# A change to a kernel

A Trainium2 kernel in raw Bass. Each change is traced through the code before it is run; then its result is given, and at the end why.

## The inputs

From the reference program:

~~~python
kernel_name = 'mk_adaln_attn_ffn_d1_seqx_r4_553b1d'
~~~

The reference program's inputs, by name, type and shape:

~~~text
x: float32 [8, 512, 256]
cond_1024: float32 [8, 256]
L0_cond_Wx: float32 [256, 256]
L0_cond_Wh: float32 [256, 256]
L0_cond_b: float32 [256]
L0_attn_A_log: float32 [64]
L0_attn_D: float32 [256]
L0_attn_C_re: float32 [256, 64]
L0_attn_C_im: float32 [256, 64]
L0_attn_log_dt: float32 [256]
L0_cond2_W_f: float32 [256, 256]
L0_cond2_b_f: float32 [256]
L0_cond2_W_i: float32 [256, 256]
L0_cond2_b_i: float32 [256]
L0_cond2_W_h: float32 [256, 256]
L0_cond2_b_h: float32 [256]
L0_ffn_router_w: float32 [256, 16]
L0_ffn_router_b: float32 [16]
L0_ffn_w_gate: float32 [16, 256, 352]
L0_ffn_w_up: float32 [16, 256, 352]
L0_ffn_w_down: float32 [16, 352, 256]
L0_ffn_sw_gate: float32 [256, 352]
L0_ffn_sw_up: float32 [256, 352]
L0_ffn_sw_down: float32 [352, 256]
~~~

## The kernel

This version passes the check below. Parts that the changes do not touch are left out, as marked.

~~~python
from contextlib import ExitStack
import concourse.bass as bass
from concourse import mybir
F32 = mybir.dt.float32
I32 = mybir.dt.int32
BF16 = mybir.dt.bfloat16
F32R = mybir.dt.float32r
ACT = mybir.ActivationFunctionType
ALU = mybir.AluOpType
AX = mybir.AxisListType
P = 128
B, S, D = 8, 512, 256
C = D // P
TB = S // P
# ... lines 15 to 19 left out
G = 8
# ... lines 21 to 36 left out
EW = 2 * C * F + 3 * D
N = B * S
PIECES = NE
EPS = 1e-8
# ... lines 41 to 44 left out
def build(nc, x_tok, x_steps, h0_rec, h0_gate, wx_d, wh_d, b_rec_d, a_bc_d, a_q_d, dt_bc_d, dt_q_d, c_q_d, d_k_d,
# ... lines 46 to 49 left out
    with ExitStack() as ctx:
        def sb(name, shape, dt=F32):
            return ctx.enter_context(nc.sbuf_tensor(name, shape, dt))
        def sem(name):
            return ctx.enter_context(nc.semaphore(name))
# ... lines 55 to 57 left out
        h0g = sb("h0g", [P, C, B])
# ... lines 59 to 66 left out
        gb = sb("gb", [P, 3, C])
# ... lines 68 to 70 left out
        consts = sb("consts", [P, 8])
# ... lines 72 to 76 left out
        sw_hi = sb("sw_hi", [P, EW], F32R)
# ... lines 78 to 86 left out
        gw = shared.enter_context(nc.sbuf_tensor("gw", [P, 3, C, D], F32))
        big = shared.enter_context(nc.sbuf_tensor("big", [P, R * D], F32))
        uT = big[:, :].rearrange("p (k t b) -> p k t b", k=C, b=B)
        hidT = big[:, :].rearrange("p (c r t) -> p c r t", c=C, t=P)
# ... lines 91 to 93 left out
        mid = shared.enter_context(nc.sbuf_tensor("mid", [P, R * D], F32))
        x1T = mid[:, :].rearrange("p (c r t) -> p c r t", c=C, t=P)
        blank = mid[:, 0:CT * DX].rearrange("p (t d) -> p t d", t=CT)
        arena = shared.enter_context(nc.sbuf_tensor("arena", [P, 11776], F32))
        def part(at, shape):
            n = 1
            for s in shape:
                n *= s
            v = arena[:, at:at + n]
            if len(shape) == 2:
                return v.rearrange("p (a b) -> p a b", a=shape[0])
            if len(shape) == 3:
                return v.rearrange("p (a b c) -> p a b c", a=shape[0], b=shape[1])
            if len(shape) == 4:
                return v.rearrange("p (a b c d) -> p a b c d", a=shape[0], b=shape[1], c=shape[2])
            return v
        tp = part(0, [2, CG, J, P + NST])
        qx = part(6144, [2, CG * NH, P])
        ust = part(8192, [2, CG, J, R])
        stt = part(9216, [2, CG * NH, R])
        xc = part(9728, [2, CG * NH, R])
        ysb = part(10240, [2, CG, P])
        kqx = part(10240, [KG * NH, P])
# ... lines 117 to 123 stand in the diff
        wt = part(7808, [2, R])
        lgT = part(8000, [2, 512])
        sw = part(9100, [EW])
        sact3 = mid[:, 6416:7952].rearrange("p (f t) -> p f t", f=3)
        ssil = part(8000, [2, 512])
# ... lines 129 to 138 left out
        def place(name, shape, dt=F32R):
            return taken.enter_context(nc.sbuf_tensor(name, shape, dt))
# ... lines 141 to 175 left out
            return i + z, 1 - z
        gate_of = lambda w: w[:, 0:C * F].rearrange("p (c f) -> p c f", c=C)
        up_of = lambda w: w[:, C * F:2 * C * F].rearrange("p (c f) -> p c f", c=C)
        down_of = lambda w: w[:, 2 * C * F:EW].rearrange("p (f d) -> p f d", f=3)
        swg, swu, swd = gate_of(sw), up_of(sw), down_of(sw)
# ... lines 181 to 193 stand in the diff
        s_kst = sem("s_kst")
        s_late = sem("s_late")
        s_t0 = [sem("s_t00"), sem("s_t01")]
        s_yst = [sem("s_yst0"), sem("s_yst1")]
        s_ewg = [sem("s_ewg0"), sem("s_ewg1")]
        s_ewd = [sem("s_ewd0"), sem("s_ewd1")]
        s_xg = [sem("s_xg0"), sem("s_xg1")]
        block = ctx.enter_context(nc.Block())
        first = ((wx, wx_d), (tri, tri_d), (brow, b_rec_d), (wh, wh_d), (h0r, h0_rec))
        loads = ((a_q, a_q_d), (dt_q, dt_q_d), (a_bc, a_bc_d),
                 (dt_bc, dt_bc_d), (c_q, c_q_d), (d_k, d_k_d), (consts, consts_d), (iota_t, iota_t_d), (rows_to, rows_to_d))
# ... lines 205 to 210 stand in the diff
        def sums_at(group, t):
            return ps[:, 2 * group + t % 2, t // 2 * W:(t // 2 + 1) * W]
        def u_out(engine, copy, half, done):
            for n in range(half, 2 * C * TB, 2):
                tb, k, bq = n // (2 * C), n // 2 % C, n % 2
                engine.wait_ge(s_utr, n + 1)
                for j in range(J):
                    last = copy(u_tok[:, Q * k:Q * k + Q, j, :].rearrange("p g (b t) -> p g b t", t=TB)[:, :, 4 * bq:4 * bq + 4, tb],
# ... lines 219 to 221 left out
        def _(sp):
# ... lines 223 to 228 left out
            sp.wait_ge(s_zero, 1)
# ... lines 230 to 232 left out
            def ahead(i, z):
                sp.wait_ge(s_xdone, 2 * i + z + 1)
                sp.dma_start(xst[:, z], x_steps[bass.ds(2 * i + 2 + z, 1)].rearrange("o p k t b -> (o p) k t b")).then_inc(s_xs[z], 16)
            def kernel_home(i):
                sp.wait_ge(s_kev, i + 1)
                for j in range(KG):
                    sp.dma_start(kv[j, :, bass.ds(i, 1)].rearrange("c q t -> (c q) t"), ksb[Q * j:Q * j + J]).then_inc(s_kst, 16)
            sp.wait_ge(s_blank, 1)
            with sp.Fori(0, PIECES) as i:
                ahead(i, 0)
                sp.dma_start(xtok[:, bass.ds(i * (R // PIECES), R // PIECES)], x_tok[:, bass.ds(i * (R // PIECES), R // PIECES)]).then_inc(s_x, 16)
                ahead(i, 1)
                sp.dma_start(slots_in[bass.ds(i * CAP, CAP)].rearrange("(p t) d -> p (t d)", p=P), blank.rearrange("p t d -> p (t d)")).then_inc(s_zf, 16)
# ... lines 246 to 251 left out
            kt = bass.AP(k_pad.tensor, 1, [[1, P], [2 * P * NG, J], [2 * P, NG], [1, P]])
            def toeplitz(z, chunk):
                for g in range(CG):
                    sp.dma_start(tp[:, z, g, :, 0:P], kt[:, :, bass.ds(chunk * CG + g, 1), :].rearrange("p j o t -> p j (o t)")).then_inc(s_t0[z], 16)
            sp.wait_ge(s_kst, 16 + 16 * KG * PIECES + 16 * KG)
            with sp.Fori(PIECES + 1, PIECES + 1 + CG) as i:
                for z in range(2):
                    ahead(i, z)
                    sp.dma_start(tp[:, z, bass.ds(i - PIECES - 1, 1), :, 0:P].rearrange("p o j t -> p (o j) t"),
                                 kt[:, :, bass.ds(i + (z * CG - PIECES - 1), 1), :].rearrange("p j o t -> p j (o t)")).then_inc(s_t0[z], 16)
                kernel_home(i)
            with sp.Fori(PIECES + 1 + CG, IT) as i:
# ... lines 264 to 267 left out
            with sp.Fori(1, NCH // 2) as i:
# ... lines 269 to 272 left out
            sp.dma_start(swg, sh_gate).then_inc(s_sw, 16)
            sp.dma_start(swu, sh_up).then_inc(s_sw, 16)
            sp.dma_start(swd, sh_down).then_inc(s_sw, 16)
            def gate_up_weights(z, e):
                sp.dma_start(gate_of(ew[:, z]), ex_gate[bass.ds(e, 1)].rearrange("o p c f -> (o p) c f")).then_inc(s_ewg[z], 16)
                sp.dma_start(up_of(ew[:, z]), ex_up[bass.ds(e, 1)].rearrange("o p c f -> (o p) c f")).then_inc(s_ewg[z], 16)
            def down_weights(z, e):
                sp.dma_start(down_of(ew[:, z]), ex_down[bass.ds(e, 1)].rearrange("o p c f -> (o p) c f")).then_inc(s_ewd[z], 16)
            def inputs(z, e):
                sp.dma_start(xg[:, z], slots_in[bass.ds(e * CAP, CAP)].rearrange("(t p) d -> p t d", p=P)).then_inc(s_xg[z], 16)
            sp.wait_ge(s_idx, 1)
# ... lines 284 to 286 left out
            def first_sum(b):
                sp.wait_ge(s_sacc, b + 1)
                sp.dma_start(home[:, TB * b:TB * b + TB], xtok[:, TB * b:TB * b + TB]).then_inc(s_out, 16)
# ... lines 290 to 296 left out
            with sp.Fori(0, NE // 2 - 1) as i:
# ... lines 298 to 309 left out
        def _(pool):
            pool.memset(zero[:], 0.0).then_inc(s_zero, 1)
            pool.memset(blank, 0.0).then_inc(s_rows, 1)
            def decay_args(z, chunk, done):
                d = dta_q[:, bass.ds(CG * chunk, CG), :].rearrange("p g h -> p (g h)")
                pool.tensor_tensor(qx[:, z], d.unsqueeze(2).to_broadcast([P, CG * NH, P]), iota_t[:].unsqueeze(1).to_broadcast([P, CG * NH, P]), ALU.mult).then_inc(done, 1)
            def kernel_args(i):
                d = dta_q[:, bass.ds(KG * i, KG), :].rearrange("p g h -> p (g h)")
                pool.tensor_tensor(kqx, d.unsqueeze(2).to_broadcast([P, KG * NH, P]), iota_t[:].unsqueeze(1).to_broadcast([P, KG * NH, P]), ALU.mult).then_inc(s_kq, 1)
            def power_args(z, chunk):
                pool.tensor_tensor(tp[:, z, :, :, P:P + NST].rearrange("p g j n -> p (g j) n"), dt_bc[:, bass.ds(CG * chunk, CG), :].rearrange("p g j -> p (g j)").unsqueeze(2).to_broadcast([P, CG * J, NST]),
                                   a_bc[:].unsqueeze(1).to_broadcast([P, CG * J, NST]), ALU.mult).then_inc(s_pa, 1)
# ... lines 322 to 331 left out
            zeros = zero[:, 0:C * G * B].rearrange("p (k t b) -> p k t b", k=C, b=B)
            def keep(i, half):
                group = hring[:, G * half:G * half + G][:, ::-1].rearrange("p t k b -> p k t b")
                pool.wait_ge(s_zero, 1)
                pool.wait_ge(s_h, 4 * G * i + 2 * G * half + 2 * G + 2)
                pool.tensor_tensor(uT[:, :, bass.ds(i * (-2 * G) + (S - G - G * half), G), :], group, zeros, ALU.add).then_inc(s_hist, 1)
            with pool.Fori(0, IT) as i:
                keep(i, 0)
                pool.wait_ge(s_zero, 1)
# ... lines 341 to 343 left out
            def conv_args(s, z):
                pool.wait_ge(s_zero, 1)
                pool.wait_ge(s_tmm, s + 1)
                power_args(z, s + 2)
                pool.wait_ge(s_zero, 1)
                pool.wait_ge(s_qmm, 2 * s + 2)
                decay_args(z, s + 2, s_qa)
# ... lines 351 to 391 stand in the diff
                    pool.tensor_tensor(xtok[:, 4 * b:4 * b + 4, c * P:(c + 1) * P], xtok[:, 4 * b:4 * b + 4, c * P:(c + 1) * P],
                                       hid_tok[:, 4 * b:4 * b + 4, c * P:(c + 1) * P], ALU.add).then_inc(s_hadd, 1)
            def early_products(b):
                for f, (f0, fw) in enumerate(FT):
                    pool.wait_ge(s_ssil, 3 * b + f + 1)
                    if b >= 1:
                        pool.wait_ge(s_sdn, b)
                    pool.tensor_tensor(sact3[0:fw, f], early_sil[0:fw, f], early_up[0:fw, f], ALU.mult).then_inc(s_sact, 1)
# ... lines 400 to 406 stand in the diff
                add_hidden(b)
            pool.wait_ge(s_zf, 16 * NE)
            pool.wait_ge(s_idx, 1)
            pool.wait_ge(s_wt, 1)
            pool.tensor_copy(hid_tok[:, :, D], rows_to[:, 0:R])
            for k in range(K):
# ... lines 413 to 416 left out
                for r in range(R):
                    pool.indirect_dma_start(out=slots_in[:, :], out_offset=bass.IndirectOffsetOnAxis(ap=idx[:, k, r:r + 1], axis=0),
                                            in_=hid_tok[:, r, :], in_offset=None, bounds_check=NE * CAP - 1, oob_is_err=False).then_inc(s_sc, 16)
            def rows_of(i, z):
# ... lines 421 to 423 left out
                pool.wait_ge(s_zero, 1)
                pool.tensor_copy(share[:, z], xg[:, z, :, D + 1])
                pool.tensor_copy(dest[:, z], xg[:, z, :, D]).then_inc(s_dest, 1)
            def results_home(i, z):
# ... lines 428 to 430 left out
                for t in range(CT):
                    pool.wait_ge(s_eev, 10 * i + 5 * z + t + 1)
                    pool.wait_ge(s_zero, 1)
                    pool.indirect_dma_start(out=out[:, :], out_offset=bass.IndirectOffsetOnAxis(ap=dest[:, z, t:t + 1], axis=0),
                                            in_=yo[:, z, t], in_offset=None, bounds_check=N + CAP - 1, oob_is_err=True, compute_op=ALU.add).then_inc(s_yst[z], 16)
# ... lines 436 to 443 left out
        def _(pe):
            pe.wait_ge(s_ps0, 1)
            pe.wait_ge(s_zero, 1)
# ... lines 447 to 495 left out
            with pe.Fori(0, IT) as i:
# ... lines 497 to 502 left out
            for tb in range(TB):
# ... lines 504 to 511 left out
            def own_block(s, z, wait):
# ... lines 513 to 515 left out
                for g in range(CG):
                    if wait and g % 2 == 0:
# ... lines 518 to 539 left out
            def by_time(s, z, wait):
                pe.wait_ge(s_y, 2 * s + 2)
                if wait:
# ... lines 543 to 556 left out
            with pe.Fori(2, NCH // 2) as i:
                for z in range(2):
                    own_block(2 * i + z, z, True)
                    carried(2 * i + z - 1, 1 - z)
                    by_time(2 * i + z - 2, z, True)
            carried(NCH - 1, 1)
            by_time(NCH - 2, 0, True)
# ... lines 564 to 571 stand in the diff
                        last = nc.tensor.transpose(ps[:, 6 + c, tb * P:(tb + 1) * P], xtok[:, 4 * b + tb, c * P:(c + 1) * P], ident[:])
                    last.then_inc(s_x1tr, 1)
# ... lines 574 to 603 stand in the diff
                if b >= EARLY and f == 0:
                    pe.wait_ge(s_swlo, 1)
                    pe.wait_ge(s_shlo, b - EARLY + 1)
                for of, bank in zip((gate_of, up_of), shared_banks(3 * b + f)):
                    for c in range(C):
                        parts = ((sw_hi, sh_hi), (sw_hi, sh_lo), (sw_lo, sh_hi)) if b >= EARLY else ((sw, None),)
                        for p, (w, h) in enumerate(parts):
                            v = h[b % 2][:, c] if h else hidT[:, c, 4 * b:4 * b + 4, :].rearrange("p r t -> p (r t)")
                            last = nc.tensor.matmul(ps[0:fw, bank, :], of(w)[:, c, f0:f0 + fw], v, start=c == 0 and p == 0, stop=c == C - 1 and p == len(parts) - 1)
                last.then_inc(s_smm, 1)
            def shared_down(b):
# ... lines 615 to 619 left out
                    pe.wait_ge(s_sacc, b)
                parts = ((sact_hi, sw_hi), (sact_hi, sw_lo), (sact_lo, sw_hi)) if b >= EARLY else ((sact3, sw),)
                for tb in range(TB):
                    for f, (f0, fw) in enumerate(FT):
                        for p, (a, w) in enumerate(parts):
# ... lines 625 to 634 stand in the diff
                    last = nc.tensor.matmul(ps[Q * (b % J):Q * (b % J) + NE, 4 + b // J, :].rearrange("p (r t) -> p r t", r=TB), rw[:, c], hidT[:, c, 4 * b:4 * b + 4, :],
                                            start=c == 0, stop=c == C - 1, tile_position=(0, Q * (b % J)))
                return last
            for b in range(B - 2):
                logits(b)
            hid_turned(B - 2)
            pe.wait_ge(s_hid, 2 * B)
            for b in range(B - 2, B):
                last = logits(b)
            last.then_inc(s_lg, 1)
            pe.wait_ge(s_lge, 1)
            pe.wait_ge(s_ssil, 1)
            for q in range(2):
                for tb in range(TB):
                    last = nc.tensor.transpose(ps[:, 2 * q, tb * P:(tb + 1) * P], lgT[:, q, tb * P:(tb + 1) * P], ident[:])
            last.then_inc(s_ltr, 1)
            hid_turned(B - 1)
# ... lines 652 to 661 left out
            def shared_next(b, f):
                nf = 3 * b + f
                if nf == 3:
                    pe.wait_ge(s_z, 1)
                elif nf - 2 < 3 * EARLY:
# ... lines 667 to 670 left out
            for b in range(B):
# ... lines 672 to 674 left out
                if b == 1:
                    pe.wait_ge(s_cnt, 1)
                    pe.wait_ge(s_hev, 2 * B)
                    for h in range(2):
                        last = nc.tensor.matmul(ps[:, 6 + h, :], tri[:, h], rt[:, 9], start=True, stop=True)
                    last.then_inc(s_rank, 1)
# ... lines 681 to 685 left out
            def gate_up(i, z, first):
                pe.wait_ge(s_xev, 6 * i + 3 * z + 3)
                pe.wait_ge(s_wlg, 2 * i + z + 1)
                for m in range(6):
# ... lines 690 to 693 left out
                    for h, of in enumerate((gate_of, up_of)):
                        for c in range(C):
                            for p, (w, v) in enumerate(((ew_hi[:, z], xgT_hi), (ew_hi[:, z], xgT_lo), (ew_lo[z], xgT_hi))):
# ... lines 697 to 699 left out
            def down(i, z, first, turn=None):
                pe.wait_ge(s_wld, 2 * i + z + 1)
                for t in range(CT):
# ... lines 703 to 705 left out
                    for f, (f0, fw) in enumerate(FT):
                        for p, (a, w) in enumerate(((eact_hi[z], ew_hi[:, z]), (eact_hi[z], ew_lo[z]), (eact_lo[z], ew_hi[:, z]))):
# ... lines 708 to 722 left out
            with pe.Fori(1, NE // 2 - 1) as i:
# ... lines 724 to 729 left out
        def _(act):
            act.preload_act_table(ACT.Tanh)
            act.wait_ge(s_const, LOADED)
            nc.scalar.activation(a_bc[:], a_bc[:], ACT.Exp).then_inc(s_dtm, 1)
            nc.scalar.activation(a_q[:], a_q[:], ACT.Exp).then_inc(s_dtm, 1)
            nc.scalar.activation(dt_bc[:], dt_bc[:], ACT.Exp).then_inc(s_dtm, 1)
            nc.scalar.activation(dt_q[:], dt_q[:], ACT.Exp).then_inc(s_dtm, 1)
            act.wait_ge(s_dta, 1)
            nc.scalar.activation(lam[:], dta_q[:, 0:NG], ACT.Exp, scale=-float(P)).then_inc(s_lam, 1)
            def steps(i):
                for n in range(2 * G):
# ... lines 741 to 745 left out
                    if 2 <= n < 2 + KG * NH:
                        if n == 2:
                            act.wait_ge(s_kq, i + 1)
                        last = nc.scalar.activation(kqx[:, n - 2], kqx[:, n - 2], ACT.Exp, scale=-1.0)
                        if n == 1 + KG * NH:
                            last.then_inc(s_kqe, 1)
            with act.Fori(0, IT) as i:
                steps(i)
            def powers(s, z):
                act.wait_ge(s_pa, s + 1)
                nc.scalar.activation(tp[:, z, :, :, P:P + NST], tp[:, z, :, :, P:P + NST], ACT.Exp, scale=consts[:, 4:5]).then_inc(s_pe, 1)
            def decays(s, z):
                act.wait_ge(s_qa, s + 1)
                nc.scalar.activation(qx[:, z], qx[:, z], ACT.Exp, scale=-1.0).then_inc(s_qe, 1)
            powers(0, 0)
            u_out(act, lambda to, v: nc.scalar.activation(to, v, ACT.Copy), 1, s_uea)
# ... lines 762 to 764 left out
            def sums_out(s, z, hb, wait):
                if wait and hb == 0:
                    act.wait_ge(s_ytr, s - 1)
                act.wait_ge(s_qmm, 2 * s + hb + 1)
                nc.scalar.activation(ysb[:, z, 2 * hb:2 * hb + 2], ps[:, 2 * z + hb, 0:2 * (P + NST)].rearrange("p (g t) -> p g t", g=2)[:, :, 0:P], ACT.Copy).then_inc(s_y, 1)
# ... lines 770 to 774 left out
            with act.Fori(1, NCH // 2 - 1) as i:
# ... lines 776 to 781 left out
                for hb in range(2):
                    sums_out(NCH - 2 + z, z, hb, True)
            act.preload_act_table(ACT.Sigmoid)
            def x1_out(b):
                for c in range(C):
# ... lines 787 to 798 stand in the diff
                    act.wait_ge(s_htr, 2 * b + c + 1)
# ... lines 800 to 821 stand in the diff
                gate, up = shared_banks(nf)
                if nf >= 3 * EARLY:
                    if nf >= 3 * EARLY + 2:
                        act.wait_ge(s_salo, nf - 3 * EARLY - 1)
                    nc.scalar.activation(ssil[0:fw, nf % 2], ps[0:fw, gate, :], ACT.Silu).then_inc(s_ssil, 1)
# ... lines 827 to 830 left out
                nc.scalar.activation(early_up[0:fw, nf % 3], ps[0:fw, up, :], ACT.Copy).then_inc(s_ssil, 1)
            for nf in range(2):
                shared_silu(nf)
            hid_out(B - 2)
            act.wait_ge(s_lg, 1)
            act.wait_ge(s_hid, 2 * B)
            nc.scalar.activation(lgT, ps[:, 4:6, :], ACT.Copy).then_inc(s_lge, 1)
            hid_out(B - 1)
            act.wait_ge(s_z, 1)
            nc.scalar.activation(rt[:, 1], rt[:, 1], ACT.Exp).then_inc(s_e, 1)
            act.preload_act_table(ACT.Silu)
            def gate_up_hi(i, z, part):
                if part == 0:
                    act.wait_ge(s_ewg[z], 32 * i + 32)
                at = (gate_of, up_of)[part]
                last = nc.scalar.activation(at(ew_hi[:, z]), at(ew[:, z]), ACT.Copy)
                if part == 1:
                    last.then_inc(s_whg, 1)
            def down_hi(i, z, wait):
                act.wait_ge(s_ewd[z], 16 * i + 16)
                if wait:
                    act.wait_ge(s_edn, 10 * i + 5 * z - 5)
                nc.scalar.activation(down_of(ew_hi[:, z]), down_of(ew[:, z]), ACT.Copy).then_inc(s_whd, 1)
            def inputs_hi(i, z, units):
                for u in units:
# ... lines 856 to 858 left out
                    if u < 2:
                        ins = nc.scalar.activation(xgT_hi[:, u, 0:n * P], ps[:, bank, 0:n * P], ACT.Copy)
                    else:
                        ins = nc.scalar.activation(xgT_hi[:, :, t * P:(t + 1) * P], ps[:, bank, at * P:(at + n) * P].rearrange("p (c t) -> p c t", c=C), ACT.Copy)
                    ins.then_inc(s_xhi, 1)
            def results_out(i, z, wait, turn=None):
                act.wait_ge(s_dest, 2 * i + z + 1)
                for t in range(CT):
                    act.wait_ge(s_edn, 10 * i + 5 * z + t + 1)
                    if wait and t == 0:
                        act.wait_ge(s_yst[z], 16 * CT * i)
                    nc.scalar.activation(yo[:, z, t], ps[:, 4 + (z + t) % 2, 0:D], ACT.Copy, scale=share[:, z, t:t + 1]).then_inc(s_eev, 1)
                    if turn is not None and t == 2:
                        inputs_hi(*turn, (2,))
            def expert(i, z, first, second, third, more):
                def product_hi(m):
# ... lines 875 to 877 left out
                    nc.scalar.activation(eact_hi[z][0:fw, f, hf * HALF:(hf + 1) * HALF], eprod[0:fw, m % 2], ACT.Copy).then_inc(s_ehi, 1)
# ... lines 879 to 897 left out
            def shared_hidden_hi(b):
                if b == EARLY + 1:
                    act.wait_ge(s_sact, 3 * EARLY)
                nc.scalar.activation(sh_hi[b % 2][:], hidT[:, :, 4 * b:4 * b + 4, :].rearrange("p c r t -> p c (r t)"), ACT.Copy).then_inc(s_shhi, 1)
            def shared_product_hi(nf):
# ... lines 903 to 907 left out
                nc.scalar.activation(sact_hi[0:fw, f], ssil[0:fw, nf % 2], ACT.Copy).then_inc(s_sahi, 1)
# ... lines 909 to 934 left out
        def _(dve):
            chain = [0]
            def link(ins):
                ins.then_inc(s_c, 1)
                chain[0] = chain[0] + 1
                dve.wait_ge(s_c, chain[0])
# ... lines 941 to 946 left out
            nc.vector.tensor_tensor(dta_q[:], dt_q[:].unsqueeze(2).to_broadcast([P, NG + KG, NH]), a_q[:].unsqueeze(1).to_broadcast([P, NG + KG, NH]), ALU.mult).then_inc(s_dta, 1)
            def kernel_states(i):
                c = c_q[:, bass.ds(KG * i, KG), :].rearrange("p g h -> p (g h)")
                nc.vector.tensor_tensor(cblk.rearrange("p g h j -> p (g h) j"), c.unsqueeze(2).to_broadcast([P, KG * NH, J]), consts[:, 0:J].unsqueeze(1).to_broadcast([P, KG * NH, J]), ALU.mult).then_inc(s_kc, 1)
            def kernel_out(i):
                dve.wait_ge(s_kmm, i + 1)
                dve.wait_ge(s_kst, 16 * KG * i + 16)
                nc.vector.tensor_scalar(ksb[:, 1:P], ps[:, 4, 1:P], 1.0, None, ALU.mult)
                nc.vector.tensor_tensor(ksb[:, 0:1], ps[:, 4, 0:1], d_k[:, bass.ds(i, 1)], ALU.add).then_inc(s_kev, 1)
# ... lines 956 to 967 left out
            with dve.Fori(0, IT) as i:
                steps(i)
            u_out(dve, lambda to, v: nc.vector.tensor_copy(to, v), 0, s_uev)
            def states(z, chunk):
                nc.vector.tensor_scalar(ust[:, z].rearrange("p g j r -> p (g j r)"), u_tok[:, bass.ds(CG * chunk, CG)].rearrange("p g j r -> p (g j r)"), 1.0, None, ALU.mult).then_inc(s_ust, 1)
            def carry(chunk, z):
# ... lines 974 to 977 left out
                link(last)
                sv = stt[:, z].rearrange("p n (b t) -> p n b t", t=TB)
                lv = lam[:, bass.ds(CG * chunk, CG), :].rearrange("p g h -> p (g h)").unsqueeze(2).to_broadcast([P, CG * NH, B])
                for tb in range(1, TB - 1):
                    link(nc.vector.tensor_tensor(ctmp, sv[:, :, :, tb - 1], lv, ALU.mult))
                    link(nc.vector.tensor_tensor(sv[:, :, :, tb], sv[:, :, :, tb], ctmp, ALU.add))
                cv = c_q[:, bass.ds(CG * chunk, CG), :].rearrange("p g h -> p (g h)").unsqueeze(2).unsqueeze(3).to_broadcast([P, CG * NH, B, TB - 1])
                nc.vector.tensor_tensor(xc[:, z].rearrange("p n (b t) -> p n b t", t=TB)[:, :, :, 1:TB], sv[:, :, :, 0:TB - 1], cv, ALU.mult).then_inc(s_xc, 1)
            def add_x(chunk, z):
                dve.wait_ge(s_ytr, chunk + 1)
                for j in range(J):
                    xv = xtok[:, :, bass.ds(NG * j + CG * chunk, CG)].rearrange("p r g -> p g r")
                    last = nc.vector.tensor_tensor(xv, ps[:, 4 + z, :].rearrange("p (g j r) -> p j g r", g=CG, j=J)[:, j], xv, ALU.add)
# ... lines 991 to 995 left out
            base = chain[0]
# ... lines 997 to 1001 left out
            assert chain[0] == base + 2 * PER
            with dve.Fori(1, NCH // 2 - 1) as i:
                chain[0] = i * (2 * PER) + base
# ... lines 1005 to 1008 left out
            chain[0] = base + PER * (NCH - 2)
            for z in range(2):
                carry(NCH - 2 + z, z)
                add_x(NCH - 4 + z, z)
# ... lines 1013 to 1047 stand in the diff
                    dve.wait_ge(s_hadd, 2 * b + 2)
                else:
                    dve.wait_ge(s_hadd2, b - HADD + 1)
                for q in range(2):
                    last = nc.vector.tensor_tensor(xtok[:, 4 * b + 2 * q:4 * b + 2 * q + 2, :], ps[:, 4 + q, :].rearrange("p (r d) -> p r d", r=2), xtok[:, 4 * b + 2 * q:4 * b + 2 * q + 2, :], ALU.add)
                last.then_inc(s_sacc, 1)
            def shared_hidden_lo(b):
                dve.wait_ge(s_shhi, b - EARLY + 1)
                nc.vector.tensor_tensor(sh_lo[b % 2][:], hidT[:, :, 4 * b:4 * b + 4, :].rearrange("p c r t -> p c (r t)"), sh_hi[b % 2][:].bitcast(F32), ALU.subtract).then_inc(s_shlo, 1)
# ... lines 1057 to 1060 left out
            dve.wait_ge(s_ltr, 1)
            for q in range(2):
                for tb in range(TB):
                    last = nc.vector.tensor_tensor(v(0).rearrange("p (b t) e -> p b t e", t=TB)[:, J * q:J * q + J, tb], ps[:, 2 * q, tb * P:(tb + 1) * P].rearrange("p (j e) -> p j e", j=J)[:, :, 0:NE],
                                                   rb[:].unsqueeze(1).to_broadcast([P, J, NE]), ALU.add)
            link(last)
            link(nc.vector.tensor_reduce(row(0), v(0), AX.X, ALU.max))
            nc.vector.tensor_tensor(v(1), v(0), wide(0), ALU.subtract).then_inc(s_z, 1)
            dve.wait_ge(s_e, 1)
            link(nc.vector.tensor_reduce(row(1), v(1), AX.X, ALU.add))
            link(nc.vector.reciprocal(row(2), row(1)))
            link(nc.vector.tensor_tensor(v(2), v(1), wide(2), ALU.mult))
            for k in range(K):
                p, val, at, eq, oh = 2 + 4 * k, 3 + k, 5 + k, 3, 4 + k
                if k == 1:
                    link(nc.vector.scalar_tensor_tensor(v(p), v(4), -4.0, v(2), ALU.mult, ALU.add))
                link(nc.vector.tensor_reduce(row(val), v(p), AX.X, ALU.max))
                link(nc.vector.tensor_tensor(v(eq), v(p), wide(val), ALU.is_equal))
                link(nc.vector.scalar_tensor_tensor(v(eq), v(eq), -float(NE), each(iota_e[:, 0]), ALU.mult, ALU.add))
                link(nc.vector.tensor_reduce(row(at), v(eq), AX.X, ALU.min))
                link(nc.vector.tensor_tensor(v(oh), each(iota_e[:, 1]), wide(at), ALU.is_equal))
            nc.vector.tensor_tensor(v(9), v(4), v(5), ALU.add).then_inc(s_cnt, 1)
            link(nc.vector.tensor_tensor(row(11), row(3), row(4), ALU.add))
            link(nc.vector.tensor_scalar(row(11), row(11), 1e-9, None, ALU.add))
            link(nc.vector.reciprocal(row(11), row(11)))
            both = lambda m: sm[:, m:m + K]
            link(nc.vector.tensor_tensor(both(12), both(3), row(11).unsqueeze(1).to_broadcast([P, K, R]), ALU.mult))
            shared_sum(0)
            shared_hidden_lo(EARLY)
            dve.wait_ge(s_rank, 1)
            by_e = lambda m: rt[:, m].rearrange("p (e r) -> p e r", r=R)
            link(nc.vector.tensor_copy(by_e(7), ps[:, 7, :].rearrange("p (r e) -> p e r", e=NE)))
            link(nc.vector.tensor_tensor_scan(rt[:, 8], resets[:].rearrange("p e r -> p (e r)"), rt[:, 7], 0.0, ALU.mult, ALU.add))
            link(nc.vector.tensor_tensor(v(3), ps[:, 6, :].rearrange("p (r e) -> p r e", e=NE), by_e(8).rearrange("p e r -> p r e"), ALU.add))
            link(nc.vector.tensor_tensor(rt[:, 10:10 + K], rt[:, 4:4 + K], rt[:, 3].unsqueeze(1).to_broadcast([P, K, R * NE]), ALU.mult))
            link(nc.vector.tensor_reduce(both(7), rt[:, 10:10 + K].rearrange("p k (r e) -> p k r e", e=NE), AX.X, ALU.add))
            nc.vector.tensor_scalar(both(9), both(7), float(CAP), None, ALU.is_lt)
            link(nc.vector.tensor_scalar(both(14), both(7), float(CAP - 1), float(NE * CAP), ALU.min, ALU.add))
            nc.vector.scalar_tensor_tensor(both(14), both(5), float(CAP), both(14), ALU.mult, ALU.add)
            link(nc.vector.tensor_scalar(both(7), both(9), -float(2 * NE * CAP), float(2 * NE * CAP), ALU.mult, ALU.add))
            nc.vector.tensor_tensor(idx[:, 0:K], both(7), both(14), ALU.add).then_inc(s_idx, 1)
            nc.vector.tensor_tensor(wt[:, 0:K], both(12), both(9), ALU.mult).then_inc(s_wt, 1)
            def shared_product_lo(nf):
                f, fw = nf % 3, FT[nf % 3][1]
                dve.wait_ge(s_sahi, nf - 3 * EARLY + 1)
                nc.vector.tensor_tensor(sact_lo[0:fw, f], ssil[0:fw, nf % 2], sact_hi[0:fw, f].bitcast(F32), ALU.subtract).then_inc(s_salo, 1)
            for b in range(1, B):
                if b >= EARLY:
                    for f, (f0, fw) in enumerate(FT):
                        nf = 3 * b + f
                        dve.wait_ge(s_ssil, nf + 1)
                        nc.vector.tensor_tensor(ssil[0:fw, nf % 2], ssil[0:fw, nf % 2], ps[0:fw, shared_banks(nf)[1], :], ALU.mult).then_inc(s_sact, 1)
# ... lines 1113 to 1119 left out
                if b >= 1 and HADD <= b + 2 < B:
                    rows = slice(TB * (b + 2), TB * (b + 3))
                    nc.vector.tensor_tensor(xtok[:, rows], xtok[:, rows], hid_tok[:, rows, 0:D], ALU.add).then_inc(s_hadd2, 1)
            def gate_up_lo(i, z, part):
# ... lines 1124 to 1126 left out
                last = nc.vector.tensor_tensor(at(ew_lo[z]), at(ew[:, z]), at(ew_hi[:, z]).bitcast(F32), ALU.subtract)
                if part == 1:
                    last.then_inc(s_wlg, 1)
            def down_lo(i, z):
                dve.wait_ge(s_whd, 2 * i + z + 1)
                nc.vector.tensor_tensor(down_of(ew_lo[z]), down_of(ew[:, z]), down_of(ew_hi[:, z]).bitcast(F32), ALU.subtract).then_inc(s_wld, 1)
            def inputs_lo(i, z, units):
                for u in units:
# ... lines 1135 to 1138 left out
                    if u < 2:
                        ins = nc.vector.tensor_tensor(xgT_lo[:, u, 0:n * P], ps[:, bank, 0:n * P], xgT_hi[:, u, 0:n * P].bitcast(F32), ALU.subtract)
                    else:
                        ins = nc.vector.tensor_tensor(xgT_lo[:, :, t * P:(t + 1) * P], ps[:, bank, at * P:(at + n) * P].rearrange("p (c t) -> p c t", c=C),
                                                      xgT_hi[:, :, t * P:(t + 1) * P].bitcast(F32), ALU.subtract)
                    ins.then_inc(s_xev, 1)
            def expert(i, z, first, more):
                def product_lo(m):
# ... lines 1147 to 1150 left out
                    nc.vector.tensor_tensor(eact_lo[z][0:fw, f, at], eprod[0:fw, m % 2], eact_hi[z][0:fw, f, at].bitcast(F32), ALU.subtract).then_inc(s_elo, 1)
                for m in range(6):
# ... lines 1153 to 1156 left out
                    nc.vector.tensor_tensor(eprod[0:fw, m % 2], esil[0:fw, m % 2], ps[0:fw, 2 + m % 2, 0:HALF], ALU.mult).then_inc(s_eact, 1)
# ... lines 1158 to 1167 left out
            for part in range(2):
                gate_up_lo(0, 0, part)
# ... lines 1170 to 1173 left out
            with dve.Fori(1, NE // 2 - 1) as i:
# ... lines 1175 to 1178 left out
def kernel(x, cond_1024, L0_cond_Wx, L0_cond_Wh, L0_cond_b, L0_attn_A_log, L0_attn_D, L0_attn_C_re, L0_attn_C_im,
# ... lines 1180 to 1190 left out
    def down(w):
        w = np.asarray(w)
        w = np.concatenate([w, np.zeros((3 * P - F, D), f32)])
        return w.reshape(3, P, D).transpose(1, 0, 2)
    x = np.asarray(x)
    cond = np.asarray(cond_1024)
    a_log, c_re, dt = np.asarray(L0_attn_A_log), np.asarray(L0_attn_C_re), np.asarray(L0_attn_log_dt)
    d_k = np.zeros((J, Q, IT), f32)
    d_k[:KG, :J] = np.asarray(L0_attn_D).reshape(J, IT, KG).transpose(2, 0, 1)
    steps = x.reshape(B, S // G, G, C, P).transpose(1, 4, 3, 2, 0)
# ... lines 1201 to 1206 stand in the diff
    tri = np.stack([np.triu(np.ones((P, P)), 1) - 1, np.ones((P, P))], 1).astype(f32)
    arrays = {
        "x_tok": x.reshape(B, TB, P, D).transpose(2, 0, 1, 3).reshape(P, R, D),
        "x_steps": np.concatenate([steps, np.zeros((2, P, C, G, B), f32)]),
        "h0_rec": rec(cond.T),
# ... lines 1212 to 1218 left out
        "dt_q": np.concatenate([np.repeat(dt.reshape(J, NG), Q, 0), np.zeros((P, KG), f32)], 1),
# ... lines 1220 to 1232 left out
        "consts": consts,
# ... lines 1234 to 1245 left out
    return got[0:N].reshape(P, B, TB, D).transpose(1, 2, 0, 3).reshape(B, S, D)
~~~

## The check

Each version is built for the chip and then run in the instruction-level simulator with its race detector on. The run must end, and the outputs must be finite and agree with the reference within bounds. A version can fail by a data race, a semaphore race, a deadlock, NaN or inf, wrong values, a read of memory that it has not written, or a refusal by the build. The simulator fills memory that was never written with NaN and refuses most reads of bytes that still belong to an earlier tile. The race detector takes semaphore waits and drains, with what follows from them, as order. Queue order serves between TensorE's matmuls and transposes, except in the row-tile case below; on another engine it does not order a compute instruction's write after an earlier compute instruction's read, whatever the distance. It also counts as data races, when nothing orders them, two engines on one PSUM bank and 32-partition quadrant, reads included; two matmuls from different row tiles of one tiling mode into one bank and quadrant; and two Pool instructions in which different Q7 cores both read or both write the same 16 partitions, the cores being counted from each operand's start partition. A wait on an engine's compute instruction covers its earlier compute instructions. Most reads of SBUF or PSUM bytes last written under another tensor's name are refused, padding included.

## Change 1, to the kernel above

~~~diff
--- before.py
+++ after.py
@@ -117,7 +117,7 @@
         ctmp = part(11264, [CG * NH, B])
         cblk = part(11328, [KG, NH, J])
         ksb = part(11392, [P])
-        gbuf = part(0, [2, 8, 512])
+        gbuf = part(0, [2 * C, 4, 512])
         rt = part(0, [14, R * NE])
         sm = part(7168, [16, R])
         idx = arena[:, 7680:7680 + 4 * R].bitcast(I32).rearrange("p (k r) -> p k r", k=4)
@@ -181,13 +181,13 @@
         ps = ctx.enter_context(nc.psum_tensor("ps", [P, 8, 512], F32))
         names = """s_first s_const s_x s_ps0 s_zero s_dtm s_dta s_lam s_kq s_kqe s_kc s_kmm s_kev s_sum s_zt s_h s_xdone s_hist
             s_utr s_uev s_uea s_ust s_pa s_pe s_qa s_qe s_tmm s_st s_xc s_qmm s_y s_ytr s_x1 s_c s_out
-            s_x1tr s_x1ev s_gmm s_fic s_r s_ap s_ip s_new s_q s_w s_cs s_hid s_htr s_hev s_hadd s_hadd2 s_lg s_lge s_ltr s_z s_e s_cnt s_rank s_idx s_wt
+            s_x1tr s_x1ev s_fmm s_cmm s_fi s_sa s_ic s_ln s_dif s_ex s_hid s_htr s_hev s_hadd s_hadd2 s_lg s_lge s_ltr s_z s_e s_cnt s_rank s_idx s_wt
             s_sw s_swhi s_swlo s_shhi s_shlo s_sahi s_salo s_smm s_ssil s_sact s_sdn s_sacc s_sc s_zf
             s_blank s_rows s_dest s_xtr s_xhi s_xev s_whg s_wlg s_whd s_wld s_emm s_esil s_eact s_ehi s_elo s_edn s_eev""".split()
         sems = {n: sem(n) for n in names}
         (s_first, s_const, s_x, s_ps0, s_zero, s_dtm, s_dta, s_lam, s_kq, s_kqe, s_kc, s_kmm, s_kev, s_sum, s_zt, s_h, s_xdone, s_hist,
          s_utr, s_uev, s_uea, s_ust, s_pa, s_pe, s_qa, s_qe, s_tmm, s_st, s_xc, s_qmm, s_y, s_ytr, s_x1, s_c, s_out,
-         s_x1tr, s_x1ev, s_gmm, s_fic, s_r, s_ap, s_ip, s_new, s_q, s_w, s_cs, s_hid, s_htr, s_hev, s_hadd, s_hadd2, s_lg, s_lge, s_ltr, s_z, s_e, s_cnt, s_rank, s_idx, s_wt,
+         s_x1tr, s_x1ev, s_fmm, s_cmm, s_fi, s_sa, s_ic, s_ln, s_dif, s_ex, s_hid, s_htr, s_hev, s_hadd, s_hadd2, s_lg, s_lge, s_ltr, s_z, s_e, s_cnt, s_rank, s_idx, s_wt,
          s_sw, s_swhi, s_swlo, s_shhi, s_shlo, s_sahi, s_salo, s_smm, s_ssil, s_sact, s_sdn, s_sacc, s_sc, s_zf,
          s_blank, s_rows, s_dest, s_xtr, s_xhi, s_xev, s_whg, s_wlg, s_whd, s_wld, s_emm, s_esil, s_eact, s_ehi, s_elo, s_edn, s_eev) = [sems[n] for n in names]
         s_xs = [sem("s_xs0"), sem("s_xs1")]
@@ -205,6 +205,9 @@
         late = ((ident, ident_d), (h0g, h0_gate), (gw, gate_w), (gb, gate_b), (rw, router_w), (rb, router_b),
                 (resets, resets_d), (iota_e, iota_e_d))
         FIRST_LOADED, LOADED, LATE = 16 * len(first), 16 * len(loads), 16 * len(late)
+        NT = 2 * C
+        def gate_bank(t, q):
+            return (2 * t) % 6 + q if q < 2 else 2 + t
         def shared_banks(nf):
             pair = nf if nf < 2 else (nf + 1) % 2
             return pair, 2 + pair
@@ -351,41 +354,6 @@
             with pool.Fori(0, NCH // 2 - 1) as i:
                 for z in range(2):
                     conv_args(2 * i + z, z)
-            def gate_products(n, b, z):
-                v = lambda m: gbuf[:, z, m]
-                started = not isinstance(n, int)
-                pool.wait_ge(s_zero, 1)
-                pool.wait_ge(s_r, n + 1)
-                pool.tensor_tensor(v(4), v(0), v(2), ALU.mult).then_inc(s_ap, 1)
-                if started:
-                    pool.wait_ge(s_zero, 1)
-                    pool.wait_ge(s_cs, n - 1)
-                pool.tensor_tensor(v(5), v(1), v(2), ALU.mult).then_inc(s_ip, 1)
-                pool.wait_ge(s_zero, 1)
-                pool.wait_ge(s_ip, n + 1)
-                pool.wait_ge(s_fic, 3 * n + 3)
-                pool.tensor_tensor(v(5), v(5), v(3), ALU.mult).then_inc(s_new, 1)
-                if started:
-                    hidden_sum(n - 2, b - 1, z)
-                if started or n == 1:
-                    scaled_new(n - 1, 1 - z)
-            def scaled_new(n, z):
-                pool.wait_ge(s_zero, 1)
-                pool.wait_ge(s_q, n + 1)
-                pool.wait_ge(s_new, n + 1)
-                pool.tensor_tensor(gbuf[:, z, 5], gbuf[:, z, 5], gbuf[:, z, 7], ALU.mult).then_inc(s_w, 1)
-            def hidden_sum(n, b, z):
-                pool.wait_ge(s_zero, 1)
-                pool.wait_ge(s_cs, n + 1)
-                pool.tensor_tensor(hidT[:, z, bass.ds(TB * b, TB), :].rearrange("p r t -> p (r t)"), gbuf[:, z, 7], gbuf[:, z, 6], ALU.add).then_inc(s_hid, 1)
-            for z in range(2):
-                gate_products(z, 0, z)
-            with pool.Fori(1, B) as b:
-                for z in range(2):
-                    gate_products(2 * b + z, b, z)
-            hidden_sum(2 * B - 2, B - 1, 0)
-            scaled_new(2 * B - 1, 1)
-            hidden_sum(2 * B - 1, B - 1, 1)
             def add_hidden(b):
                 for c in range(C):
                     pool.wait_ge(s_hev, 2 * b + c + 1)
@@ -400,7 +368,7 @@
             early_products(0)
             add_hidden(0)
             pool.wait_ge(s_swhi, 1)
-            pool.wait_ge(s_gmm, 2 * B)
+            pool.wait_ge(s_cmm, 2 * B)
             pool.tensor_tensor(sw_lo[:], sw, sw_hi[:].bitcast(F32), ALU.subtract).then_inc(s_swlo, 1)
             early_products(1)
             for b in range(1, HADD):
@@ -564,8 +532,8 @@
             by_time(NCH - 1, 1, True)
             def x1_turned(b):
                 for c in range(C):
-                    if b >= 4:
-                        pe.wait_ge(s_hev, 2 * (b - 4) + c + 1)
+                    if b >= 6:
+                        pe.wait_ge(s_hev, 2 * (b - 5 - b % 2) + 2 * (b % 2) + c - 1)
                     elif b >= 1:
                         pe.wait_ge(s_x1ev, 2 * (b - 1) + c + 1)
                     for tb in range(TB):
@@ -574,30 +542,52 @@
             def hid_turned(b):
                 pe.wait_ge(s_hid, 2 * b + 2)
                 for c in range(C):
-                    if b + 3 < B:
-                        pe.wait_ge(s_x1ev, 2 * (b + 3) + c + 1)
+                    if b % 2 == 0 and b + 5 < B:
+                        pe.wait_ge(s_x1ev, 2 * (b + 5) + c + 1)
                     else:
                         pe.wait_ge(s_hev, 2 * (b - 1) + c + 1)
                     for tb in range(TB):
                         last = nc.tensor.transpose(ps[:, 6 + c, tb * P:(tb + 1) * P], hidT[:, c, 4 * b + tb, :], ident[:])
                     last.then_inc(s_htr, 1)
+            def gate_sum(n, q):
+                b, z = n // C, n % C
+                for c in range(C):
+                    last = nc.tensor.matmul(ps[:, gate_bank(n % NT, q), :], gw[:, q, c, z * P:(z + 1) * P], x1T[:, c, 4 * b:4 * b + 4, :].rearrange("p r t -> p (r t)"), start=c == 0, stop=c == C - 1)
+                return last
+            def gate_pair(n):
+                t = n % NT
+                pe.wait_ge(s_x1ev, 2 * (n // C) + 2)
+                if t == 0 and n >= NT:
+                    pe.wait_ge(s_fi, 2 * n)
+                elif t == 3:
+                    pe.wait_ge(s_fi, 2 * (n - 3) + 2)
+                elif n >= NT:
+                    pe.wait_ge(s_ic, n - t - NT + 2 * t)
+                for q in range(2):
+                    last = gate_sum(n, q)
+                last.then_inc(s_fmm, 1)
+            def candidate(n):
+                t = n % NT
+                pe.wait_ge(s_fi, 2 * (n - t) + (4 if t < 2 else 6))
+                gate_sum(n, 2).then_inc(s_cmm, 1)
             pe.wait_ge(s_x1, NCH)
             x1_turned(0)
-            for b in range(B):
-                if 1 <= b < B - 1:
-                    x1_turned(b + 1)
-                pe.wait_ge(s_x1ev, 2 * b + 2)
-                for z in range(2):
-                    if b == 0 and z == 1:
-                        x1_turned(1)
-                    if b >= 1:
-                        pe.wait_ge(s_fic, 3 * (2 * b + z) - 3)
-                    for q in range(3):
-                        for c in range(C):
-                            last = nc.tensor.matmul(ps[:, 3 * z + q, :], gw[:, q, c, z * P:(z + 1) * P], x1T[:, c, 4 * b:4 * b + 4, :].rearrange("p r t -> p (r t)"), start=c == 0, stop=c == C - 1)
-                    last.then_inc(s_gmm, 1)
-                if 2 <= b < B - 1:
-                    hid_turned(b - 2)
+            gate_pair(0)
+            x1_turned(1)
+            gate_pair(1)
+            for p in range(B // 2):
+                gate_pair(NT * p + 2)
+                gate_pair(NT * p + 3)
+                for t in range(NT):
+                    candidate(NT * p + t)
+                if p < B // 2 - 1:
+                    x1_turned(2 * p + 2)
+                    x1_turned(2 * p + 3)
+                    gate_pair(NT * p + 4)
+                    gate_pair(NT * p + 5)
+                if p >= 1:
+                    hid_turned(2 * p - 2)
+                    hid_turned(2 * p - 1)
             pe.wait_ge(s_sw, 48)
             def shared_gate_up(b, f):
                 f0, fw = FT[f]
@@ -625,10 +615,10 @@
                             last = nc.tensor.matmul(ps[:, 4 + tb // 2, (tb % 2) * D:(tb % 2 + 1) * D], a[0:fw, f, tb * P:(tb + 1) * P], down_of(w)[0:fw, f],
                                                     start=f == 0 and p == 0, stop=f == 2 and p == len(parts) - 1)
                 last.then_inc(s_sdn, 1)
-            pe.wait_ge(s_fic, 6 * B - 3)
+            pe.wait_ge(s_fi, 4 * B)
+            pe.wait_ge(s_ic, 2 * B - 3)
             shared_gate_up(0, 0)
-            hid_turned(B - 3)
-            pe.wait_ge(s_fic, 6 * B)
+            pe.wait_ge(s_ic, 2 * B)
             shared_gate_up(0, 1)
             def logits(b):
                 for c in range(C):
@@ -787,12 +777,23 @@
                     act.wait_ge(s_zero, 1)
                     act.wait_ge(s_x1tr, 2 * b + c + 1)
                     nc.scalar.activation(x1T[:, c, bass.ds(TB * b, TB), :], ps[:, 6 + c, :].rearrange("p (r t) -> p r t", r=TB), ACT.Copy).then_inc(s_x1ev, 1)
-            def gates(n, z, wait):
-                act.wait_ge(s_gmm, n + 1)
-                if wait:
-                    act.wait_ge(s_new, n - 1)
-                for q, function in enumerate((ACT.Sigmoid, ACT.Sigmoid, ACT.Identity)):
-                    nc.scalar.activation(gbuf[:, z, q if q < 2 else 3], ps[:, 3 * z + q, :], function, bias=gb[:, q, z:z + 1]).then_inc(s_fic, 1)
+            def gates(n):
+                t, z = n % NT, n % C
+                act.wait_ge(s_fmm, n + 1)
+                if n >= NT:
+                    act.wait_ge(s_hid, n - NT + 1)
+                for q in range(2):
+                    nc.scalar.activation(gbuf[:, t, q], ps[:, gate_bank(t, q), :], ACT.Sigmoid, bias=gb[:, q, z:z + 1]).then_inc(s_fi, 1)
+            def logarithms(n):
+                t = n % NT
+                act.wait_ge(s_sa, n + 1)
+                nc.scalar.activation(gbuf[:, t, 0], gbuf[:, t, 0], ACT.Ln, bias=consts[:, 6:7])
+                nc.scalar.activation(gbuf[:, t, 2], gbuf[:, t, 2], ACT.Ln, bias=consts[:, 5:6]).then_inc(s_ln, 1)
+            def exponentials(n):
+                t = n % NT
+                act.wait_ge(s_dif, n + 1)
+                for m in (3, 0):
+                    nc.scalar.activation(gbuf[:, t, m], gbuf[:, t, m], ACT.Exp).then_inc(s_ex, 1)
             def hid_out(b):
                 for c in range(C):
                     act.wait_ge(s_zero, 1)
@@ -800,22 +801,23 @@
                     nc.scalar.activation(hid_tok[:, bass.ds(TB * b, TB), c * P:(c + 1) * P], ps[:, 6 + c, :].rearrange("p (r d) -> p r d", r=TB), ACT.Copy).then_inc(s_hev, 1)
             act.wait_ge(s_zf, 16 * NE)
             x1_out(0)
-            gates(0, 0, False)
             x1_out(1)
-            gates(1, 1, False)
-            x1_out(2)
-            for z in range(2):
-                gates(2 + z, z, True)
-            with act.Fori(2, B - 1) as b:
-                x1_out(b + 1)
-                for z in range(2):
-                    gates(2 * b + z, z, True)
-                hid_out(b - 2)
-            act.wait_ge(s_sw, 48)
-            nc.scalar.activation(sw_hi[:], sw, ACT.Copy).then_inc(s_swhi, 1)
-            for z in range(2):
-                gates(2 * B - 2 + z, z, True)
-            hid_out(B - 3)
+            for p in range(B // 2):
+                for t in range(NT):
+                    gates(NT * p + t)
+                for t in range(NT):
+                    logarithms(NT * p + t)
+                if p < B // 2 - 1:
+                    x1_out(2 * p + 2)
+                    x1_out(2 * p + 3)
+                else:
+                    act.wait_ge(s_sw, 48)
+                    nc.scalar.activation(sw_hi[:], sw, ACT.Copy).then_inc(s_swhi, 1)
+                for t in range(NT):
+                    exponentials(NT * p + t)
+                if p >= 1:
+                    hid_out(2 * p - 2)
+                    hid_out(2 * p - 1)
             def shared_silu(nf):
                 fw = FT[nf % 3][1]
                 act.wait_ge(s_smm, nf + 1)
@@ -1013,35 +1015,44 @@
             for z in range(2):
                 add_x(NCH - 2 + z, z)
             zeros = zero[:]
-            def sums(n, z):
-                dve.wait_ge(s_w, n + 1)
-                nc.vector.tensor_tensor_scan(gbuf[:, z, 7], gbuf[:, z, 5], zeros, 0.0, ALU.add, ALU.add).then_inc(s_cs, 1)
-            def divide(n, z):
-                v = lambda m: gbuf[:, z, m]
-                dve.wait_ge(s_fic, 3 * n + 2)
-                link(nc.vector.scalar_tensor_tensor(v(2), v(0), EPS, v(1), ALU.add, ALU.add))
-                nc.vector.reciprocal(v(2), v(2)).then_inc(s_r, 1)
-            def products(n, b, z):
-                v = lambda m: gbuf[:, z, m]
-                dve.wait_ge(s_ap, n + 1)
-                link(nc.vector.tensor_scalar(v(4), v(4), EPS, None, ALU.add))
-                nc.vector.tensor_tensor_scan(v(7)[:, ::-1], v(4)[:, ::-1], zeros, 1.0, ALU.mult, ALU.add).then_inc(s_q, 1)
-                nc.vector.tensor_tensor_scan(v(6), v(4), zeros, h0g[:, z, bass.ds(b, 1)], ALU.mult, ALU.add)
-            base = chain[0]
-            divide(0, 0)
-            divide(1, 1)
-            products(0, 0, 0)
-            assert chain[0] == base + 3
-            with dve.Fori(1, B) as b:
-                chain[0] = b * 4 + (base - 1)
-                for z in range(2):
-                    divide(2 * b + z, z)
-                    sums(2 * b + z - 2, z)
-                    products(2 * b + z - 1, b - (1 - z), 1 - z)
-            chain[0] = base + 4 * B - 1
-            sums(2 * B - 2, 0)
-            products(2 * B - 1, B - 1, 1)
-            sums(2 * B - 1, 1)
+            def gate_sums(n):
+                t = n % NT
+                dve.wait_ge(s_fi, 2 * n + 2)
+                link(nc.vector.tensor_tensor(gbuf[:, t, 2], gbuf[:, t, 0], gbuf[:, t, 1], ALU.add))
+                nc.vector.scalar_tensor_tensor(gbuf[:, t, 0], gbuf[:, t, 2], EPS, gbuf[:, t, 0], ALU.mult, ALU.add).then_inc(s_sa, 1)
+            def input_parts(n):
+                t, z = n % NT, n % C
+                dve.wait_ge(s_cmm, n + 1)
+                nc.vector.scalar_tensor_tensor(gbuf[:, t, 1], ps[:, gate_bank(t, 2), :], gb[:, 2, z:z + 1], gbuf[:, t, 1], ALU.add, ALU.mult).then_inc(s_ic, 1)
+            def log_sums(n):
+                t = n % NT
+                v = lambda m: gbuf[:, t, m]
+                dve.wait_ge(s_ln, n + 1)
+                link(nc.vector.tensor_tensor_scan(v(3)[:, ::-1], v(0)[:, ::-1], v(2)[:, ::-1], 0.0, ALU.add, ALU.subtract))
+                nc.vector.tensor_tensor_scan(v(0), v(0), v(2), 0.0, ALU.add, ALU.subtract)
+                nc.vector.tensor_tensor(v(3), v(3), v(2), ALU.subtract).then_inc(s_dif, 1)
+            def hidden(n):
+                t, b, z = n % NT, n // C, n % C
+                v = lambda m: gbuf[:, t, m]
+                dve.wait_ge(s_ex, 2 * n + 1)
+                dve.wait_ge(s_ic, n + 1)
+                link(nc.vector.tensor_tensor(v(3), v(1), v(3), ALU.mult))
+                link(nc.vector.tensor_tensor_scan(v(3), v(3), zeros, 0.0, ALU.add, ALU.add))
+                dve.wait_ge(s_ex, 2 * n + 2)
+                nc.vector.scalar_tensor_tensor(hidT[:, z, 4 * b:4 * b + 4, :].rearrange("p r t -> p (r t)"), v(0), h0g[:, z, b:b + 1], v(3), ALU.mult, ALU.add).then_inc(s_hid, 1)
+            for n in range(0, 2 * B, NT):
+                for t in range(NT):
+                    gate_sums(n + t)
+                input_parts(n)
+                input_parts(n + 1)
+                log_sums(n)
+                input_parts(n + 2)
+                log_sums(n + 1)
+                input_parts(n + 3)
+                log_sums(n + 2)
+                log_sums(n + 3)
+                for t in range(NT):
+                    hidden(n + t)
             def shared_sum(b):
                 dve.wait_ge(s_sdn, b + 1)
                 if b < HADD:
@@ -1201,6 +1212,8 @@
     consts = np.zeros((P, 8), f32)
     consts[np.arange(P), np.arange(P) // Q] = 1
     consts[:, 4] = -(np.arange(P) + 1)
+    consts[:, 5] = EPS
+    consts[:, 6] = EPS * EPS
     resets = np.ones((P, NE, R), f32)
     resets[:, :, 0] = 0
     iota_e = np.stack([np.arange(NE), np.arange(NE) - NE]).astype(f32)
~~~

### Trace

1. Hunks in order.
 - `gbuf` goes from `[2, 8, 512]` to `[4, 4, 512]` at arena word 0.
 - The semaphores s_gmm, s_fic, s_r, s_ap, s_ip, s_new, s_q, s_w and s_cs go. s_fmm, s_cmm, s_fi, s_sa, s_ic, s_ln, s_dif and s_ex come.
 - `NT = 4` and `gate_bank` are new, on banks 0 to 5.
 - The Pool gate functions are removed.
 - The Pool wait before `sw_lo` becomes `s_cmm >= 16`.
 - PE: `x1_turned` and `hid_turned` (banks 6 and 7) get new waits. `gate_sum`, `gate_pair` and `candidate` are new, in a new loop order.
 - PE: the waits before `shared_gate_up(0, ·)` change, and `hid_turned(B - 3)` moves.
 - ACT: `gates`, `logarithms` and `exponentials`, in a new order.
 - DVE: `gate_sums`, `input_parts`, `log_sums` and `hidden`.
 - Host: `consts` columns 5 and 6.

2. Space. 2·8·512 = 8192 words and 4·4·512 = 8192 words, so the range is the same. `lgT` at 8000 overlaps `gbuf[:, 3, 3]` (7680 to 8191). ACT writes `lgT` after `act.wait_ge(s_hid, 2 * B)`, and the sixteenth s_hid increment is the last `hidden`. That closes it. Where `early_sil` and `early_up` lie is left out.

3. Arithmetic. v2 = f+i and v0 = EPS·(f+i)+f. The Ln biases are EPS² for v0 and EPS for v2. The difference is ln(f/(s+EPS)+EPS), the logarithm of the old decay. The reversed scan less v2 gives the suffix product over (s+EPS). Multiplied by (cand+bias)·i, it is the old `w`. The forward scan's exponential times `h0g`, plus the cumulative sum, is the old hidden state. All Ln arguments are positive and the exponents fall toward zero products, so no inf follows. `consts` is loaded before ACT's `s_const` wait. The values agree.

4. DVE hazards. In `log_sums` the first scan is linked before the second overwrites v(0) and before the subtraction reads v(3). s_dif on the last instruction covers the earlier ones. `gate_sums` is linked before v(0) is rewritten. `hidden` links the product and the scan and waits for `s_ex`. ACT's next `gates(n)` waits `s_hid >= n - 3`, which is the `hidden` of the same slot. No gap here.

5. Banks 0 to 5. Slot 0 has 0,1; slot 1 has 2,3; slot 2 has 4,5; slot 3 has 0,1; the candidates have 2,3,4,5.
 - `gate_pair(3)` waits s_fi 2, so gates(0) has read banks 0,1.
 - `candidate(0)` and `candidate(1)` wait s_fi 4, so banks 2,3 are read. `candidate(2)` waits 6.
 - `gate_pair(4)` waits s_fi 8. `gate_pair(5)` waits s_ic 5-1-4+2 = 2, and `gate_pair(6)` waits s_ic 4.
 - A middle trip: `gate_pair(10)` waits s_ic 8, `gate_pair(11)` s_fi 18, `candidate(8)` s_fi 20.
 - At the end, s_fi 32 and s_ic 13 free banks 0 and 2 for `shared_gate_up(0, 0)`, and s_ic 16 frees bank 3.
 These hold.

6. Banks 6 and 7, order on PE. x1(0), x1(1), x1(2), x1(3) come first. In p=1: x1(4), x1(5), hid(0), hid(1). In p=2: x1(6), x1(7), hid(2), hid(3). In p=3: hid(4), hid(5). Then hid(6) and hid(7). Every use must follow the ACT copy of the previous one.
 - x1(1) to x1(5) take `s_x1ev >= 2(b-1)+c+1`, the previous copy exactly.
 - hid(0) waits s_x1ev 11+c, the copy of x1(5). hid(2) waits 15+c, the copy of x1(7). hid(1), hid(3), hid(4) and onward wait s_hev of the previous one.

7. x1(6). The wait is `2 * (b - 5 - b % 2) + 2 * (b % 2) + c - 1`, which for b=6 gives 2+0+c-1 = c+1. The previous user is hid(1), whose copy is s_hev 3+c. Is hid(1)'s copy left unordered? Between them PE passed `candidate(8)` with s_fi 20. The ACT order is hid_out(0), hid_out(1), then gates(8) onward, so s_fi above 16 lies after hid_out(1), and a wait on an engine's compute instruction covers its earlier compute instructions. It closes through s_fi.

8. x1(7). The same formula with b=7 gives 2·1+2·1+c-1 = c+3. The previous writer of bank 6+c is x1(6), issued just before it on PE, and its reader is ACT `x1_out(6)`, s_x1ev 13+c. Does anything bring that count into PE before the x1(7) transposes? The `elif b >= 1` branch with s_x1ev is skipped at b=7. PE's latest waits are s_fi 22 from `candidate(11)`, s_hev 1 and 2 from x1(6), and s_hev 3 and 4 here. On ACT, hid_out(1) raises s_hev to 4 in p=1. `x1_out(6)` comes in p=2 after gates(8..11) and logarithms(8..11). None of those waits reaches `x1_out(6)`.

9. Timing on this path. s_hev 3 and 4 are already met when PE gets to x1(7), because s_fi 22 implies them. PE therefore transposes token block 7 into bank 6 straight after block 6, while ACT's `nc.scalar.activation(x1T[:, c, ...], ps[:, 6 + c, :]...)` for block 6 only waits `s_x1tr >= 13 + c`. ACT's read and PE's later write of one bank are unordered. The Trainium skill's PSUM page says TensorE write against ScalarE read on one bank and quadrant is a collision unless semaphores guard it.

10. Deadlock. ACT `hid_out(0)` needs hid(0), which sits after gate_pair(8) (s_fi 16) and gate_pair(9) (s_ic 6). Both come from ACT gates(7) and DVE input_parts(5), which precede it. ACT `x1_out(6)` needs PE x1(6), which needs only s_fi 22 and earlier s_hev. The last group needs s_sw 48, issued by SP; its own gates are left out. No cycle appears in the printed lines.

11. Semaphores. s_x1tr totals 16 from PE alone and s_x1ev totals 16 from ACT alone. Each new semaphore has one incrementing engine. The Pool wait `s_cmm >= 16` matches sixteen candidates. Nothing mixes.

12. Weighing. The one unguarded place is x1(7) onto banks 6 and 7 before `x1_out(6)` has read them. It holds on every schedule, since no wait carries the order. Wrong values for block 6 would follow too, but the race detector meets the unordered pair. The forecast is a data race on PSUM.

Verdict before the run: it fails with a data race (chance of passing: 4 in 100).

### Result

The version failed with a data race.

~~~text
PsumBankConflict: PSUM bank conflict (core 0): Activation READ(ps) and the earlier PE WRITE(ps) both use PSUM bank 6, partitions 0-31, and nothing orders them: the earlier instruction is PE instruction #12172 and engine Activation is only synchronized with PE instructions through #12164.
Prior Instruction I-2625 :  PE Matmult out=[dt.float32@ps_set+3456:[[4096, 128], [1, 128]]] in=[dt.float32@ident_set:[[128, 128], [1, 128]], dt.float32@xtok_set+7936:[[8192, 128], [1, 128]]] start_tensor_calc=True stop_tensor_calc=True is_transpose=True tile_size=(128, 128) tile_position=(0, 0)  update:S[s_x1tr]++1
Current Instruction I-4719 : ACT Activation wait:S[s_x1tr]>=13 out=[dt.float32@mid_set+3072:[[8192, 128], [1, 512]]] in=[dt.float32@ps_set+3072:[[4096, 128], [1, 512]], 0, 1, 0] func=ActivationFunctionType.Copy  update:S[s_x1ev]++1
~~~

## Trying a fix

Step 8 found this fault. PE Matmult I-2625, instruction #12172, reads `xtok_set+7936` and writes bank 6. It is block 7's last transpose there, while I-4719, waiting `s_x1tr>=13`, still copies block 6. At `b >= 6`, block 7 needs `s_x1ev` 13 + c and block 6 `s_hev` 3 + c.

~~~diff
--- before.py
+++ after.py
@@ -533,6 +533,6 @@
             def x1_turned(b):
                 for c in range(C):
-                    if b >= 6:
-                        pe.wait_ge(s_hev, 2 * (b - 5 - b % 2) + 2 * (b % 2) + c - 1)
+                    if b == B - 2:
+                        pe.wait_ge(s_hev, 2 * (b - 5) + c + 1)
                     elif b >= 1:
                         pe.wait_ge(s_x1ev, 2 * (b - 1) + c + 1)
~~~

Block 7 now takes the `s_x1ev` branch and waits for 13 + c, the copy of block 6 out of the same bank. Block 6 waits directly for `hid_out(1)`. `x1_out(6)` needs only gates and logarithms 8 to 11, whose matmuls PE issues before block 7, so no cycle follows. Banks 0 to 5 and the other turned blocks recount correctly. What remains is a hidden second fault, in left-out overlays or in the accuracy of the logarithms. Chance of passing: 82 in 100.

The patched version passed the check.

It was not run on a chip. The `s_x1ev` wait cures the fault for block 7 and gives up PE's start on that block before ACT's copy of block 6. The new block 6 wait restates an order that `s_fi` already carried, and was not tested alone. The forecast's "needs only gates and logarithms 8 to 11" is false: `x1_out(6)` also waits for `s_x1tr` 13 + c, which PE raises in block 6, before block 7.

## Why change 1 failed

The rule is in the Trainium skill's PSUM page: order accesses by bank and quadrant. Before the change, `hid_turned(3)` stood between blocks 6 and 7 on PE. It waited for `s_x1ev` 13+c, and block 7 then waited for `s_hev` 7+c, the copy of that turn. The new order puts the two blocks side by side.

A chip can be harmed too: where the TensorE write and the ScalarE read meet there, an error is raised and the read is mostly corrupted, and an overwrite before the copy loses block 6 (not run).

The trace in hindsight. Step 8 decided it: it computed c+3 for b = 7 and showed that no earlier wait reaches `x1_out(6)`. Step 9 named the two accesses.

Step 7's doubt, block 6 waiting only for c+1 where hid(1)'s copy is 3+c, closes through `s_fi` 20 and 22. The repair rewrites that wait as well, so the passing run does not test the old one.

The pass of the patched version settles in the simulator the arithmetic of step 3, the banks 0 to 5 of step 5 and the deadlock question of step 10. Steps 2 and 10 touched left-out lines: the place of `early_sil` and `early_up`, and the SP waits before `s_sw`. Step 12's wrong values for block 6 were not run.

To carry over. When a change reorders the users of a shared PSUM bank and the waits are formulas of the block number, list each bank's users in issue order. Evaluate every branch for both parities, down to the last block, against the count of the copy that must come just before. A lower count is enough where an earlier wait already carries that order, as `s_fi` does for block 6.
